# A change to a kernel

A Trainium2 kernel in Tile for eight cores. Each change is traced through the code before it is run; then its result is given, and at the end why.

## The reference

~~~python
import numpy as np
import jax
import jax.numpy as jnp
def _softmax(x, axis=-1):
    return jax.nn.softmax(x, axis=axis)
def _gelu(x):
    return jax.nn.gelu(x, approximate=True)
def _silu(x):
    return jax.nn.silu(x)
def _sigmoid(x):
    return jax.nn.sigmoid(x)
def _layernorm(x, axis=-1, eps=1e-05):
    m = jnp.mean(x, axis=axis, keepdims=True)
    v = jnp.var(x, axis=axis, keepdims=True)
    return (x - m) / jnp.sqrt(v + eps)
def _scatter_add(tgt, idx, src, axis=0):
    return tgt.at[idx].add(src)
def _segment_sum(src, seg, n):
    return jax.ops.segment_sum(src, seg, n)
kernel_name = 'mk_adj_preln_d1_adj_r2_9347f2'
def setup_float32(seed: int=0):
    np.random.seed(seed)
    _w = jnp.asarray
    def _rec_inputs():
        import jax
        import jax.numpy as jnp
        _gk = jax.random.key(0)
        x = 7.22e-05 + 1 * jax.random.normal(jax.random.fold_in(_gk, 1), (32, 256, 512), jnp.float32)
        _a = jax.random.bernoulli(jax.random.fold_in(_gk, 2), 0.0078125, (32, 256, 256))
        _a = jnp.logical_or(_a, jnp.swapaxes(_a, -1, -2))
        _a = jnp.logical_or(_a, jnp.eye(256, dtype=bool))
        _af = _a.astype(jnp.float32)
        _af = _af * jax.random.uniform(jax.random.fold_in(_gk, 3), (32, 256, 256), jnp.float32, 0.05, 4.42607)
        adj = _af
        return (x, adj)
    x, adj = _rec_inputs()
    def _L0_gnn_setup():
        import jax, jax.numpy as jnp
        import numpy as np
        NUM_HEADS = 16
        key = jax.random.key(0)
        ks = jax.random.split(key, 7)
        B, N, D = (16, 256, 512)
        return {'x': jax.random.normal(ks[0], (B, N, D), dtype=jnp.float32), 'spatial_encoding': jax.random.normal(ks[1], (B, N, N), dtype=jnp.float32), 'edge_encoding': jax.random.normal(ks[2], (B, N, N), dtype=jnp.float32), 'Wq': jax.random.normal(ks[3], (D, D), dtype=jnp.float32) * D ** (-0.5), 'Wk': jax.random.normal(ks[4], (D, D), dtype=jnp.float32) * D ** (-0.5), 'Wv': jax.random.normal(ks[5], (D, D), dtype=jnp.float32) * D ** (-0.5), 'Wo': jax.random.normal(ks[6], (D, D), dtype=jnp.float32) * D ** (-0.5)}
    _L0_gnn_all = _L0_gnn_setup()
    _L0_gnn_in = {k: v for k, v in _L0_gnn_all.items() if k in ('Wq', 'Wk', 'Wv', 'Wo')}
    del _L0_gnn_all
    return {'x': x, 'adj': adj, 'L0_gnn_Wq': _L0_gnn_in['Wq'], 'L0_gnn_Wk': _L0_gnn_in['Wk'], 'L0_gnn_Wv': _L0_gnn_in['Wv'], 'L0_gnn_Wo': _L0_gnn_in['Wo']}
def reference_float32(x, adj, L0_gnn_Wq, L0_gnn_Wk, L0_gnn_Wv, L0_gnn_Wo):
    import jax
    import jax.numpy as jnp
    def _L0_gnn_ref(x, spatial_encoding, edge_encoding, Wq, Wk, Wv, Wo):
        import jax, jax.numpy as jnp
        import numpy as np
        NUM_HEADS = 16
        B, N, D = x.shape
        H = NUM_HEADS
        hd = D // H
        scale = D ** (-0.5)
        def split_heads(t):
            return t.reshape(B, N, H, hd).transpose(0, 2, 1, 3)
        q = split_heads(x @ Wq.T)
        k = split_heads(x @ Wk.T)
        v = split_heads(x @ Wv.T)
        bias = (spatial_encoding + edge_encoding)[:, None]
        a = jnp.einsum('bhnd,bhmd->bhnm', q, k) * scale + bias
        row_nonzero = jnp.any(a != 0, axis=-1, keepdims=True)
        a = jnp.where(row_nonzero, a, -jnp.inf)
        p = jax.nn.softmax(a, axis=-1)
        p = jnp.where(jnp.isnan(p), 0.0, p)
        o = jnp.einsum('bhnm,bhmd->bhnd', p, v)
        o = o.transpose(0, 2, 1, 3).reshape(B, N, D)
        return o @ Wo.T
    h = jnp.maximum(_layernorm(x, axis=-1), 0.0)
    x = x + _L0_gnn_ref(h, adj, adj, L0_gnn_Wq, L0_gnn_Wk, L0_gnn_Wv, L0_gnn_Wo)
    return x
_drawn_inputs = setup_float32
def setup_float32(seed=0):
    import zlib
    import numpy as np
    out = dict(_drawn_inputs(seed))
    spreads = {}
    factors = {'L0_gnn_Wq': 3.433, 'L0_gnn_Wk': 3.386}
    for name, (base, spread) in spreads.items():
        noise = np.random.default_rng([zlib.crc32(name.encode()), seed]).standard_normal(out[name].shape)
        drawn = base * np.exp(spread * noise) if base else spread * noise
        out[name] = jnp.asarray(drawn.astype(out[name].dtype))
    for name, factor in factors.items():
        out[name] = (out[name] * factor).astype(out[name].dtype)
    return out
def setup_inputs():
    return {k: jnp.asarray(v).astype(jnp.bfloat16) for k, v in setup_float32(0).items()}
def reference(**inputs):
    out = reference_float32(**{k: v.astype(jnp.float32) for k, v in inputs.items()})
    return jax.tree.map(lambda v: v.astype(jnp.bfloat16), out)
~~~

## The kernel

This version passes the check below.

~~~python
from concourse import bass, mybir
from concourse.masks import make_identity
from concourse.libnrt import (
    PhysicalAddress,
    get_dma_mask_from_physical,
    logical_to_physical_core_id,
)
A = mybir.ActivationFunctionType
ALU = mybir.AluOpType
ET = mybir.EngineType
BF = mybir.dt.bfloat16
F32 = mybir.dt.float32
NB = 4
D = 512
N = 256
H = 16
SCALE = 512.0 ** -0.5
EPS = 1e-5
R_LO, R_HI = 1e-30, 1e6
BIAS_LO, BIAS_HI = 1e-30, 900.0
FLAGS = 18
def input_shard_spec():
    return {}
def _to_rank0(arm):
    base = arm.logical - arm.logical % 8
    dst = logical_to_physical_core_id(base)
    pa = PhysicalAddress.from_phys(dst, node_id=arm.node_id_4)
    return pa, get_dma_mask_from_physical(arm.pa.phys, dst)
def _arrivals(arm):
    base = arm.logical - arm.logical % 8
    masks = [
        get_dma_mask_from_physical(logical_to_physical_core_id(base + q), arm.pa.phys)
        for q in range(1, 8)
    ]
    return sum(bin(m).count("1") for m in masks)
def kernel(tc, ins, outs):
    nc = tc.nc
    x, adj, out = ins["x"], ins["adj"], outs[0]
    wq, wk, wv, wo = (ins["L0_gnn_" + n] for n in ("Wq", "Wk", "Wv", "Wo"))
    outv = out.rearrange("(r b) (c p) d -> p r b c d", b=NB, p=128)
    with (
        tc.sbuf_pool(name="const", bufs=1) as cp,
        tc.sbuf_pool(name="work", bufs=2) as wp,
        tc.sbuf_pool(name="small", bufs=4) as sp,
        tc.psum_pool(name="ps_s", bufs=2) as ps_s,
        tc.psum_pool(name="ps_o", bufs=1) as ps_o,
        tc.psum_pool(name="ps_m", bufs=3) as ps_m,
    ):
        land = [cp.tile([128, 7, D + FLAGS * (i == 7)], BF, name=f"land{i}") for i in range(8)]
        xs = [cp.tile([128, 2, D], BF, name=f"x{b}") for b in range(NB)]
        ad = [cp.tile([128, 2, N], BF, name=f"adj{b}") for b in range(NB)]
        wraw = {n: cp.tile([128, m, D], BF, name="raw_" + n) for n, m in (("q", 2), ("k", 2))}
        vpart_raw = cp.tile([128, 2, 128], BF, name="vpart_raw")
        vpart = cp.tile([128, 2, 128], BF, name="vpart")
        wvT = cp.tile([128, 4, D], BF, name="wvT")
        part_raw = cp.tile([128, 4, 128], BF, name="part_raw")
        part = cp.tile([128, 4, 128], BF, name="part")
        parts = cp.tile([128, 8, 4, 128], BF, name="parts")
        def load_w(eng, n, t, lo=0, hi=4):
            eng.dma_start(
                out=wraw[n][:, lo:hi, :],
                in_=t[lo * 128:hi * 128, :].rearrange("(c p) d -> p c d", p=128),
            )
        def load_x(eng, b, r, lo=0, hi=2):
            eng.dma_start(
                out=xs[b][:, lo:hi, :],
                in_=x[r * NB + b, lo * 128:hi * 128, :].rearrange("(c p) d -> p c d", p=128),
            )
        def load_adj(eng, b, r):
            eng.dma_start(out=ad[b][:], in_=adj[r * NB + b].rearrange("(c p) d -> p c d", p=128))
        def load_block(dst, t, r):
            d, e = r // 2 * 128, r % 2 * 256
            nc.sync.dma_start(out=dst, in_=t[e:e + 256, d:d + 128].rearrange("(c p) d -> p c d", p=128))
        def load_part(r):
            load_block(vpart_raw[:], wv, r)
            g, t, d = 2 + r // 4, (wq, wk)[r // 2 % 2], r % 2 * 256
            nc.sync.dma_start(
                out=part_raw[:, 0:2, :].rearrange("p a b -> p (a b)"), in_=t[g * 128:(g + 1) * 128, d:d + 256]
            )
            load_block(part_raw[:, 2:4, :], wo, r)
        for arm in tc.SwitchCoreId([ET.SP, ET.Activation], n=128):
            r = arm.logical % 8
            load_x(nc.sync, 0, r, 0, 1)
            load_w(nc.scalar, "q", wq, 0, 1)
            load_x(nc.sync, 0, r, 1, 2)
            load_w(nc.scalar, "k", wk, 0, 1)
            load_part(r)
            load_w(nc.sync, "q", wq, 1, 2)
            load_w(nc.scalar, "k", wk, 1, 2)
            load_adj(nc.sync, 0, r)
            load_x(nc.sync, 1, r)
        warm = cp.tile([128, D], BF, name="warm")
        nc.vector.memset(warm[:], 0.0)
        ident = cp.tile([128, 128], BF, name="ident")
        make_identity(nc, ident[:])
        half = cp.tile([128, 2, 1], F32, name="half")
        nc.gpsimd.memset(half[:], -0.5)
        nc.gpsimd.memset(land[7][:, :, D:], 1.0)
        ones = cp.tile([128, 1], BF, name="ones")
        nc.gpsimd.memset(ones[:], 1.0)
        vs = [cp.tile([128, 2, H, 33], BF, name=f"v{b}") for b in range(2)]
        for t in vs:
            nc.gpsimd.memset(t[:, :, :, 32:33], 1.0)
        wqkT = [cp.tile([128, 2, 4, 128], BF, name=f"wqkT{g}") for g in range(2)]
        def qk_weight(g, i, d):
            if g < 2:
                return wqkT[g][:, i, d, :]
            return parts[:, (g - 2) * 4 + i * 2 + d // 2, d % 2, :]
        def wo_weight(g, lo=0, hi=2):
            return parts[:, 2 * g + lo:2 * g + hi, 2:4, :].rearrange("p r a b -> p r (a b)")
        def evac(eng, dst, src):
            if eng is nc.scalar:
                eng.activation(dst, src, A.Copy)
            else:
                eng.tensor_copy(dst, src)
        def transpose_rows(dst, n, g):
            for d in range(4):
                nc.tensor.transpose(dst[:, d, :], wraw[n][:, g, d * 128:(d + 1) * 128], ident[:])
        def transpose_qk_pe(g, pool, tag):
            pt = pool.tile([128, 2, 4, 128], BF, name="pt_w", tag=tag)
            for i, n in enumerate("qk"):
                transpose_rows(pt[:, i], n, g)
            return pt
        def transpose_qk(g, eng):
            evac(eng, wqkT[g][:], transpose_qk_pe(g, ps_m, "m")[:])
        def row_stats(src, mv):
            st = sp.tile([128, 6], F32, name="st")
            nc.vector.bn_stats(st[:], src)
            nc.vector.bn_aggr(mv, st[:])
        mvs = {}
        def rsqrt(mv, n):
            rstd = sp.tile([128, n, 1], F32, name="rstd")
            nc.vector.tensor_scalar(out=rstd[:], in0=mv[:, :, 1:2], scalar1=EPS, scalar2=None, op0=ALU.add)
            nc.gpsimd.tensor_tensor(out=rstd[:], in0=rstd[:], in1=half[:, 0:n], op=ALU.pow)
            return rstd
        def layernorm_stats(b, c):
            if c == 0:
                mvs[b] = sp.tile([128, 2, 2], F32, name="mv")
            row_stats(xs[b][:, c, :], mvs[b][:, c, :])
        def layernorm(b):
            xh = wp.tile([128, 2, D], BF, name="xh")
            layernorm_stats(b, 1)
            mv = mvs[b]
            rstd = rsqrt(mv, 2)
            shift = sp.tile([128, 2, 1], F32, name="shift")
            nc.gpsimd.tensor_tensor(out=shift[:], in0=mv[:, :, 0:1], in1=rstd[:], op=ALU.mult)
            nc.gpsimd.tensor_scalar(out=shift[:], in0=shift[:], scalar1=-1.0, scalar2=None, op0=ALU.mult)
            for c in range(2):
                nc.gpsimd.tensor_scalar(
                    out=xh[:, c, :], in0=xs[b][:, c, :], scalar1=rstd[:, c, :], scalar2=shift[:, c, :],
                    op0=ALU.mult, op1=ALU.add,
                )
            return xh
        def first_layernorm():
            mvs, rstds, xhs = [], [], []
            for c in range(2):
                mv = sp.tile([128, 1, 2], F32, name="mv0")
                row_stats(xs[0][:, c, :], mv[:, 0, :])
                mvs.append(mv)
                rstds.append(rsqrt(mv, 1))
            def apply(c):
                t = wp.tile([128, D], BF, name="xh0")
                nc.vector.tensor_scalar(
                    out=t[:], in0=xs[0][:, c, :], scalar1=mvs[c][:, 0, 0:1], scalar2=rstds[c][:, 0, :],
                    op0=ALU.subtract, op1=ALU.mult,
                )
                xhs.append(t)
            apply(0)
            return xhs, lambda: apply(1)
        def h_transpose(b, xh, hT=None):
            pt = ps_m.tile([128, 4, N], BF, name="pt_h", tag="m")
            for d in range(4):
                for c in range(2):
                    nc.tensor.transpose(pt[:, d, c * 128:(c + 1) * 128], xh[:, c, d * 128:(d + 1) * 128], ident[:])
            if hT is None:
                hT = wp.tile([128, 4, N], BF, name="hT")
            nc.vector.tensor_scalar(out=hT[:], in0=pt[:], scalar1=0.0, scalar2=None, op0=ALU.max)
            return hT
        def first_h_half(c, xh, hT):
            pt = ps_m.tile([128, 4, 128], BF, name="pt_h0", tag="m")
            for d in range(4):
                nc.tensor.transpose(pt[:, d, :], xh[:, d * 128:(d + 1) * 128], ident[:])
            nc.vector.tensor_scalar(
                out=hT[:, :, c * 128:(c + 1) * 128], in0=pt[:], scalar1=0.0, scalar2=None, op0=ALU.max
            )
        def edge(b):
            pt = ps_m.tile([128, 2, N], BF, name="pt_a", tag="m")
            for m in range(2):
                for c in range(2):
                    nc.tensor.transpose(pt[:, m, c * 128:(c + 1) * 128], ad[b][:, c, m * 128:(m + 1) * 128], ident[:])
            E = wp.tile([128, 2, N], BF, name="E")
            nc.scalar.activation(E[:], pt[:], A.Exp, scale=2.0)
            return E
        def values(b, m, hT, eng=None):
            pv = ps_m.tile([128, D], F32, name="pv", tag="m")
            for d in range(4):
                nc.tensor.matmul(
                    pv[:], hT[:, d, m * 128:(m + 1) * 128], wvT[:, d, :], start=d == 0, stop=d == 3
                )
            evac(eng or (nc.scalar, nc.vector)[m], vs[b % 2][:, m, :, 0:32], pv[:].rearrange("p (h e) -> p h e", h=H))
        def first_qk_half(c, hT, pq, qk):
            cs = slice(c * 128, (c + 1) * 128)
            for i in range(2):
                for d in range(4):
                    nc.tensor.matmul(
                        pq[:, i, :], wqkT[0][:, i, d, :], hT[:, d, cs], start=d == 0, stop=d == 3
                    )
            nc.scalar.activation(qk[:, :, cs], pq[:], A.Copy)
        def qk_proj(b, g, hT, eng=None):
            pq = ps_m.tile([128, 2, N], F32, name="pq", tag="m")
            for i in range(2):
                for d in range(4):
                    nc.tensor.matmul(pq[:, i, :], qk_weight(g, i, d), hT[:, d, :], start=d == 0, stop=d == 3)
            qk = wp.tile([128, 2, N], BF, name="qk", bufs=6)
            evac(eng or nc.scalar, qk[:], pq[:])
            return qk
        def scores(qk):
            ss = [ps_s.tile([128, 2, 2, N], F32, name="s", tag="s") for _ in range(2)]
            for m in range(2):
                for h in range(4):
                    j = 32 * h
                    nc.tensor.matmul(
                        ss[h // 2][:, h % 2, m, :], qk[j:j + 32, 1, m * 128:(m + 1) * 128], qk[j:j + 32, 0, :],
                        start=True, stop=True, tile_position=(j, 0),
                    )
            ps = []
            for t in ss:
                p = wp.tile([128, 2, 2, N], BF, name="p", bufs=4)
                nc.scalar.activation(p[:], t[:], A.Exp, scale=SCALE)
                ps.append(p)
            return ps
        def scores_half(qks, c):
            ss = [ps_s.tile([128, 2, 2, 2, 128], F32, name="sh", tag="s") for _ in range(2)]
            for gi, t in enumerate(qks):
                for m in range(2):
                    for h in range(4):
                        j = 32 * h
                        nc.tensor.matmul(
                            ss[h // 2][:, h % 2, gi, m, :], t[j:j + 32, 1, m * 128:(m + 1) * 128],
                            t[j:j + 32, 0, c * 128:(c + 1) * 128], start=True, stop=True, tile_position=(j, 0),
                        )
            ps = []
            for t in ss:
                p = wp.tile([128, 2, 2, 2, 128], BF, name="p", bufs=4)
                nc.scalar.activation(p[:], t[:], A.Exp, scale=SCALE)
                ps.append(p)
            return ps
        def weight(p, E):
            pe = wp.tile([128, 2, 2, N], BF, name="pe", bufs=5)
            nc.vector.tensor_tensor(
                out=pe[:], in0=p[:], in1=E[:].unsqueeze(1).to_broadcast([128, 2, 2, N]), op=ALU.mult
            )
            return pe
        def weight_half(p, E, c):
            pe = wp.tile([128, 4, 2, 128], BF, name="pe", bufs=5)
            nc.vector.tensor_tensor(
                out=pe[:], in0=p[:].rearrange("p h g m n -> p (h g) m n"),
                in1=E[:, :, c * 128:(c + 1) * 128].unsqueeze(1).to_broadcast([128, 4, 2, 128]), op=ALU.mult,
            )
            return pe
        def attend(b, g, pr, pe, po):
            for i in range(2):
                hh = pr * 2 + i
                for c in range(2):
                    for m in range(2):
                        nc.tensor.matmul(
                            po[:, c, hh, :], pe[:, i, m, c * 128:(c + 1) * 128],
                            vs[b % 2][:, m, g * 4 + hh, :], start=m == 0, stop=m == 1,
                        )
        def attend_half(b, g, pr, pe, po):
            for i in range(2):
                for gi in range(2):
                    h = pr * 2 + i
                    for m in range(2):
                        nc.tensor.matmul(
                            po[:, gi, h, :], pe[:, i * 2 + gi, m, :], vs[b % 2][:, m, (g + gi) * 4 + h, :],
                            start=m == 0, stop=m == 1,
                        )
        rall = cp.tile([128, NB * 4, 2, 4], F32, name="rall")
        def normalize(u, po, dst):
            r = rall[:, u]
            nc.vector.reciprocal(r, po[:, :, :, 32])
            nc.vector.tensor_tensor(
                out=dst, in0=po[:, :, :, 0:32], in1=r.unsqueeze(3).to_broadcast([128, 2, 4, 32]), op=ALU.mult
            )
        asum = cp.tile([128, NB * 2], F32, name="asum")
        def bias_range(b):
            for c in range(2):
                t = wp.tile([128, N], BF, name="sq")
                nc.scalar.activation(t[:], ad[b][:, c, :], A.Square, accum_out=asum[:, 2 * b + c:2 * b + c + 1])
        sane = cp.tile([128, 2], F32, name="sane")
        def inside(out, v, lo, hi):
            n = v.shape[1]
            a1 = sp.tile([128, 64], F32, name="a1")
            nc.vector.tensor_scalar(out=a1[:, 0:n], in0=v, scalar1=lo, scalar2=None, op0=ALU.is_ge)
            nc.vector.scalar_tensor_tensor(
                out=a1[:, 0:n], in0=v, scalar=hi, in1=a1[:, 0:n], op0=ALU.is_le, op1=ALU.mult
            )
            nc.vector.tensor_reduce(out=out, in_=a1[:, 0:n], axis=mybir.AxisListType.X, op=ALU.min)
        def rows(u0, u1):
            return rall[:, u0:u1].rearrange("p u c h -> p (u c h)")
        def check_bias():
            inside(sane[:, 0:1], asum[:], BIAS_LO, BIAS_HI)
        def check_early():
            s2 = sp.tile([128, 1], F32, name="s2")
            inside(s2[:], rows(0, 8), R_LO, R_HI)
            nc.vector.tensor_tensor(out=sane[:, 1:2], in0=sane[:, 0:1], in1=s2[:], op=ALU.mult)
        def check_middle(dst):
            s3 = sp.tile([128, 1], F32, name="s3")
            inside(s3[:], rows(8, 14), R_LO, R_HI)
            nc.vector.tensor_tensor(out=dst, in0=sane[:, 1:2], in1=s3[:], op=ALU.mult)
        def check_late(dst):
            v = rows(14, 16)
            ge = sp.tile([128, 16], F32, name="ge")
            nc.vector.tensor_scalar(out=ge[:], in0=v, scalar1=R_LO, scalar2=None, op0=ALU.is_ge)
            nc.vector.scalar_tensor_tensor(
                out=dst, in0=v, scalar=R_HI, in1=ge[:], op0=ALU.is_le, op1=ALU.mult
            )
        def o_transpose(osb, c, oT):
            pt = ps_m.tile([128, 4, 128], BF, name="pt_o", tag="m")
            for g in range(4):
                nc.tensor.transpose(pt[:, g, :], osb[:, c, g, :], ident[:])
            nc.vector.tensor_copy(oT[:, c], pt[:])
        def project(b, c, oT, res, how):
            py = ps_m.tile([128, D], F32, name="py", tag="m")
            if how == "pe":
                nc.tensor.matmul(py[:], ident[:], xs[b][:, c, :], start=True, stop=False)
            for g in range(4):
                nc.tensor.matmul(
                    py[:], oT[:, c, g, :], wo_weight(g), start=g == 0 and how != "pe", stop=g == 3
                )
            if how == "dve":
                nc.vector.tensor_tensor(out=res, in0=py[:], in1=xs[b][:, c, :], op=ALU.add)
            elif how == "pe":
                evac(nc.scalar, res, py[:])
            else:
                y = wp.tile([128, D], F32, name="y")
                evac(nc.scalar, y[:], py[:])
                nc.gpsimd.tensor_tensor(out=res, in0=y[:], in1=xs[b][:, c, :], op=ALU.add)
        sent = []
        def deliver(cc, i, res):
            b, c = divmod(i, 2)
            sent.append(res)
            for arm in tc.SwitchCoreId([ET.Pool, ET.SP], n=128):
                r = arm.logical % 8
                if r == 0:
                    cc.wait_inc(cc.sems[i], _arrivals(arm), acquire=[land[i][:]])
                    nc.sync.dma_start(out=outv[:, 0, b, c, :], in_=res[:, 0:D])
                    nc.sync.dma_start(out=outv[:, 1:8, b, c, :], in_=land[i][:, :, 0:D])
                else:
                    pa, mask = _to_rank0(arm)
                    cc.remote_dma(
                        land[i][:, r - 1, :], res[:], remote_sem=cc.sems[i],
                        pid=pa.pnc, routing_id=pa.rid, dma_engine_mask=mask, local_sem=cc.sems[10],
                    )
        def slow_batch(i):
            xb = cp.tile([128, 2, D], BF, name="s_x")
            nc.sync.dma_start(out=xb[:], in_=x[bass.ds(i, 1)].rearrange("o (c p) d -> p (o c) d", p=128))
            ab = cp.tile([128, 2, N], BF, name="s_adj")
            nc.sync.dma_start(out=ab[:], in_=adj[bass.ds(i, 1)].rearrange("o (c p) d -> p (o c) d", p=128))
            bias = cp.tile([128, 2, N], F32, name="s_bias")
            nc.vector.tensor_scalar(out=bias[:], in0=ab[:], scalar1=2.0, scalar2=None, op0=ALU.mult)
            xn = cp.tile([128, 2, D], BF, name="s_xh")
            mv = sp.tile([128, 2, 2], F32, name="s_mv", bufs=1)
            for c in range(2):
                row_stats(xb[:, c, :], mv[:, c, :])
            rstd = rsqrt(mv, 2)
            for c in range(2):
                nc.vector.tensor_scalar(
                    out=xn[:, c, :], in0=xb[:, c, :], scalar1=mv[:, c, 0:1], scalar2=rstd[:, c, :],
                    op0=ALU.subtract, op1=ALU.mult,
                )
            ht = cp.tile([128, 4, N], BF, name="s_hT")
            h_transpose(0, xn, ht)
            v = cp.tile([128, 2, D], BF, name="s_v")
            for m in range(2):
                pv = ps_m.tile([128, D], F32, name="pv", tag="m")
                for d in range(4):
                    nc.tensor.matmul(
                        pv[:], ht[:, d, m * 128:(m + 1) * 128], wvT[:, d, :], start=d == 0, stop=d == 3
                    )
                nc.vector.tensor_copy(v[:, m, :], pv[:])
            o = cp.tile([128, 2, 4, 128], BF, name="s_o")
            ot = cp.tile([128, 2, 4, 128], BF, name="s_oT")
            for g in range(4):
                qkg = qk_proj(0, g, ht)
                for k in range(2):
                    heads = [(i, c) for i in range(2) for c in range(2)]
                    s_ = ps_s.tile([128, 2, 2, N], F32, name="s_s", tag="s")
                    for i, c in heads:
                        j = 64 * k + 32 * i
                        nc.tensor.matmul(
                            s_[:, i, c, :], qkg[j:j + 32, 0, c * 128:(c + 1) * 128], qkg[j:j + 32, 1, :],
                            start=True, stop=True, tile_position=(j, 0),
                        )
                    a = wp.tile([128, 2, 2, N], F32, name="s_a")
                    nc.vector.scalar_tensor_tensor(
                        out=a[:], in0=s_[:], scalar=SCALE, in1=bias[:].unsqueeze(1).to_broadcast([128, 2, 2, N]),
                        op0=ALU.mult, op1=ALU.add,
                    )
                    top = sp.tile([128, 4, 2, 2], F32, name="s_top")
                    nc.vector.tensor_reduce(
                        out=top[:, 0], in_=a[:], axis=mybir.AxisListType.X, op=ALU.max, negate=True
                    )
                    nc.vector.tensor_reduce(
                        out=top[:, 1], in_=a[:], axis=mybir.AxisListType.X, op=ALU.max,
                        apply_absolute_value=True,
                    )
                    w = wp.tile([128, 2, 2, N], BF, name="s_p")
                    for i, c in heads:
                        nc.scalar.activation(
                            w[:, i, c, :], a[:, i, c, :], A.Exp, bias=top[:, 0, i, c:c + 1], scale=1.0,
                            accum_out=top[:, 2, i, c:c + 1],
                        )
                    nc.vector.reciprocal(top[:, 3], top[:, 2])
                    nc.vector.scalar_tensor_tensor(
                        out=top[:, 3], in0=top[:, 1], scalar=0.0, in1=top[:, 3], op0=ALU.is_gt, op1=ALU.mult
                    )
                    pt = ps_m.tile([128, 2, 2, 2, 128], BF, name="s_pt", tag="m")
                    for i, c in heads:
                        for m in range(2):
                            nc.tensor.transpose(pt[:, i, c, m, :], w[:, i, c, m * 128:(m + 1) * 128], ident[:])
                    wt = wp.tile([128, 2, 2, 2, 128], BF, name="s_wt")
                    nc.vector.tensor_copy(wt[:], pt[:])
                    po = ps_o.tile([128, 2, 2, 32], F32, name="s_po", tag="o")
                    for i, c in heads:
                        j = g * 128 + 64 * k + 32 * i
                        for m in range(2):
                            nc.tensor.matmul(
                                po[:, i, c, :], wt[:, i, c, m, :], v[:, m, j:j + 32], start=m == 0, stop=m == 1
                            )
                    nc.vector.tensor_tensor(
                        out=o[:, :, g, 64 * k:64 * k + 64].rearrange("p c (i e) -> p i c e", i=2), in0=po[:],
                        in1=top[:, 3].unsqueeze(3).to_broadcast([128, 2, 2, 32]), op=ALU.mult,
                    )
            for c in range(2):
                o_transpose(o, c, ot)
                py = ps_m.tile([128, D], F32, name="py", tag="m")
                for g in range(4):
                    nc.tensor.matmul(py[:], ot[:, c, g, :], wo_weight(g), start=g == 0, stop=g == 3)
                y = wp.tile([128, D], BF, name="s_y")
                nc.vector.tensor_tensor(out=y[:], in0=py[:], in1=xb[:, c, :], op=ALU.add)
                nc.sync.dma_start(
                    out=out[bass.ds(i, 1), c * 128:(c + 1) * 128, :].rearrange("o p d -> p (o d)"), in_=y[:]
                )
        hT, E, qk, xh, p, pe, po, osb, oT = {}, {}, {}, {}, {}, {}, {}, {}, {}
        py = {}
        cc = None
        def f_ln0(b):
            layernorm_stats(b, 0)
        def f_ln(b):
            xh[b] = layernorm(b)
        def f_h(b):
            hT[b] = h_transpose(b, xh[b])
        def f_e(b):
            E[b] = edge(b)
        def f_qk(b, g, eng=None):
            qk[b, g] = qk_proj(b, g, hT[b], eng)
        def f_arrived(i, t):
            cc.wait_inc(cc.sems[i], arrive[i], acquire=[t[:]])
        def f_v(b, m, eng=None):
            values(b, m, hT[b], eng)
        def f_ot(b, c):
            if c == 0:
                oT[b] = wp.tile([128, 2, 4, 128], BF, name="oT")
            o_transpose(osb[b], c, oT[b])
        def f_out(b, c, how="dve"):
            res = wp.tile([128, D], BF, name="res", bufs=8)
            project(b, c, oT[b], res[:], how)
            deliver(cc, b * 2 + c, res)
        def last_ot(gs):
            b = NB - 1
            pt = ps_m.tile([128, 2, 128], BF, name="pt_l", tag="m")
            for g in gs:
                nc.tensor.transpose(pt[:, g % 2, :], osb[b][:, 1, g, :], ident[:])
            nc.vector.tensor_copy(oT[b][:, 1, gs[0]:gs[0] + 2, :], pt[:])
        def last_mm(gs):
            b = NB - 1
            if gs[0] == 0:
                for k in range(2):
                    py[k] = ps_m.tile([128, 256], F32, name=f"py{k}", tag="m")
            for k in range(2):
                cols = slice(k * 256, (k + 1) * 256)
                if gs[0] == 0:
                    nc.tensor.matmul(py[k][:], ident[:], xs[b][:, 1, cols], start=True, stop=False)
                for g in gs:
                    nc.tensor.matmul(py[k][:], oT[b][:, 1, g, :], wo_weight(g, k, k + 1), start=False, stop=g == 3)
        FULL = 4 * (NB - 1)
        U = 4 * NB
        def f_s(u):
            if u < FULL:
                p[u] = scores(qk[divmod(u, 4)])
            else:
                c, g = (u - FULL) // 2, (u - FULL) % 2 * 2
                p[u] = scores_half([qk[NB - 1, g], qk[NB - 1, g + 1]], c)
        def f_w(u, i):
            if u < FULL:
                t = weight(p[u][i], E[u // 4])
            else:
                t = weight_half(p[u][i], E[NB - 1], (u - FULL) // 2)
            pe.setdefault(u, []).append(t)
        def f_p(u, pool=ps_o, tag="o"):
            if u < FULL:
                b, g = divmod(u, 4)
                po = pool.tile([128, 2, 4, 33], F32, name="po", tag=tag)
                if g == 0:
                    osb[b] = wp.tile([128, 2, 4, 128], BF, name="osb")
                for i in range(2):
                    attend(b, g, i, pe[u][i], po)
                dst = osb[b][:, :, g, :].rearrange("p c (h e) -> p c h e", h=4)
            else:
                b, c, g = NB - 1, (u - FULL) // 2, (u - FULL) % 2 * 2
                po = pool.tile([128, 2, 4, 33], F32, name="po", tag=tag)
                if u == FULL:
                    osb[b] = wp.tile([128, 2, 4, 128], BF, name="osb")
                for i in range(2):
                    attend_half(b, g, i, pe[u][i], po)
                dst = osb[b][:, c, g:g + 2, :].rearrange("p g (h e) -> p g h e", h=4)
            normalize(u, po, dst)
        def f_check():
            check_middle(res[:, D:D + 1])
        prog = {}
        S, W, P = (lambda u: (f_s, u)), (lambda u, i: (f_w, u, i)), (lambda u: (f_p, u))
        prog[0] = [S(0), (f_qk, 0, 1, nc.vector), (f_arrived, 8, wvT), (f_v, 0, 0), W(0, 0), W(0, 1)]
        prog[1] = [S(1), (f_v, 0, 1), W(1, 0), (f_arrived, 9, parts), (f_qk, 0, 2), P(0), W(1, 1)]
        zeroth = {u: [] for u in range(16)}
        first, second = {u: [] for u in range(16)}, {u: [] for u in range(16)}
        first[2] = [(f_h, 1), (f_qk, 0, 3), (f_e, 1)]
        second[2] = [(f_ln0, 2)]
        second[3] = [(f_v, 1, 0), (f_ln, 2)]
        for b in range(1, NB):
            u = 4 * b
            first[u] = [(f_v, b, 1)]
            if b + 1 < NB:
                zeroth[u + 1] = [(f_ot, b - 1, 0), (f_ot, b - 1, 1)]
                second[u + 1] = [(f_h, b + 1), (f_out, b - 1, 0)]
                second[u + 2] = [(f_out, b - 1, 1)]
                first[u + 2] = [(f_e, b + 1)]
                second[u + 3] = [(f_v, b + 1, 0)]
                if b + 2 < NB:
                    second[u + 2].append((f_ln0, b + 2))
                    second[u + 3].append((f_ln, b + 2))
        for b, u in enumerate((4, 5, 8, 9)):
            second[u].append((bias_range, b))
        second[10].append((check_bias,))
        second[11].append((check_early,))
        for u in range(2, U):
            prog[u] = [S(u)] + zeroth[u] + [P(u - 1)] + first[u] + [W(u, 0), W(u, 1)]
            if u + 2 < FULL + 2:
                prog[u].append((f_qk, *divmod(u + 2, 4)))
            prog[u] += second[u]
        prog[12] = [
            S(12), (f_qk, 3, 2), W(12, 0), P(11), (f_qk, 3, 3), W(12, 1), (f_ot, 2, 0), (f_ot, 2, 1),
        ]
        prog[13] = [S(13), (f_v, 3, 1), (f_out, 2, 0, "pe"), W(13, 0), W(13, 1)]
        prog[14] = [S(14), P(12), (f_p, 13, ps_m, "m"), (f_out, 2, 1, "pe"), W(14, 0), W(14, 1), (f_check,)]
        prog[15] = [S(15), (f_ot, 3, 0), P(14), W(15, 0), W(15, 1), (f_out, 3, 0, "pe"), (last_ot, (0, 1))]
        with (
            tc.collective(replica_groups=[list(range(8))], shared_outs=[t[:] for t in land] + [wvT[:], parts[:]], sems=11) as cc,
            tc.manual_schedule(engines={ET.PE, ET.Activation, ET.DVE, ET.Pool}),
        ):
            wps = ps_m.tile([128, D], F32, name="wps", tag="m")
            for _ in range(7):
                nc.tensor.matmul(wps[:], warm[:, 0:128], warm[:], start=True, stop=True)
            arrive = {}
            def broadcast(i, dst, src):
                arrive[i] = cc.remote_dma_broadcast_einops(
                    dst, src, remote_sem=cc.sems[i], repeat="R p f -> S p R f",
                )
            def blocks(src, dst, name):
                pt = ps_m.tile([128, 4, 128], BF, name=name, tag="m")
                n = src.shape[1]
                for k in range(n):
                    nc.tensor.transpose(pt[:, k, :], src[:, k, :], ident[:])
                return pt[:, 0:n, :]
            xh0, rest = first_layernorm()
            pt0 = ps_s.tile([128, 2, 4, 128], BF, name="pt_w", tag="s")
            transpose_rows(pt0[:, 0], "q", 0)
            ptv = blocks(vpart_raw, vpart, "pt_v")
            transpose_rows(pt0[:, 1], "k", 0)
            evac(nc.scalar, wqkT[0][:, 0], pt0[:, 0])
            evac(nc.vector, vpart[:], ptv)
            rest()
            broadcast(
                8, wvT[:].rearrange("p d (r f) -> p (d r) f", r=2), vpart[:].rearrange("p a b -> p (a b)")
            )
            evac(nc.scalar, wqkT[0][:, 1], pt0[:, 1])
            ptp = blocks(part_raw, part, "pt_p")
            evac(nc.scalar, part[:], ptp)
            broadcast(9, parts[:].rearrange("p r a b -> p r (a b)"), part[:].rearrange("p a b -> p (a b)"))
            hT[0] = wp.tile([128, 4, N], BF, name="hT")
            first_h_half(0, xh0[0], hT[0])
            pt1 = transpose_qk_pe(1, ps_o, "o")
            first_h_half(1, xh0[1], hT[0])
            f_e(0)
            evac(nc.vector, wqkT[1][:], pt1[:])
            for t in (ad[1], xs[2], ad[2], xs[3], ad[3]):
                nc.vector.memset(t[:, 0, 0:1], 0.0)
            for arm in tc.SwitchCoreId([ET.SP], n=128):
                r = arm.logical % 8
                load_adj(nc.sync, 1, r)
                for b in (2, 3):
                    load_x(nc.sync, b, r)
                    load_adj(nc.sync, b, r)
            qk[0, 0] = wp.tile([128, 2, N], BF, name="qk", bufs=6)
            for c in range(2):
                first_qk_half(c, hT[0], ps_s.tile([128, 2, 128], F32, name="pq0", tag="s"), qk[0, 0])
            f_ln0(1)
            f_ln(1)
            res = wp.tile([128, D + FLAGS], BF, name="res_last", bufs=1)
            nc.gpsimd.memset(res[:, D:D + 2], 1.0)
            for u in range(U):
                for f, *args in prog[u]:
                    f(*args)
            f_p(U - 1)
            last_mm((0, 1))
            last_ot((2, 3))
            check_late(res[:, D + 2:])
            last_mm((2, 3))
            evac(nc.scalar, res[:, 0:256], py[0][:])
            evac(nc.vector, res[:, 256:D], py[1][:])
            deliver(cc, 7, res)
            for arm in tc.SwitchCoreId([ET.Pool], n=128):
                if arm.logical % 8:
                    _, mask = _to_rank0(arm)
                    cc.wait_inc(cc.sems[10], 8 * bin(mask).count("1"), block_collective=True,
                                acquire_for_writing=[t[:] for t in sent])
            least = sp.tile([128, 2], F32, name="least")
            nc.vector.tensor_reduce(out=least[:, 0:1], in_=land[7][:, :, D:], axis=mybir.AxisListType.XY, op=ALU.min)
            nc.vector.tensor_reduce(out=least[:, 1:2], in_=res[:, D:], axis=mybir.AxisListType.X, op=ALU.min)
            bad = sp.tile([128, 1], BF, name="bad")
            nc.vector.tensor_scalar(out=bad[:], in0=least[:, 0:1], scalar1=least[:, 1:2], scalar2=0.5,
                                    op0=ALU.mult, op1=ALU.is_lt)
            cnt = ps_o.tile([1, 1], F32, name="cnt", tag="o")
            nc.tensor.matmul(cnt[:], bad[:], ones[:], start=True, stop=True)
            count = sp.tile([1, 1], mybir.dt.int32, name="count")
            nc.vector.tensor_copy(count[:], cnt[:])
        reg = nc.values_load(
            count[:], min_val=0, max_val=128,
            skip_runtime_bounds_check_because="the value only chooses a branch",
        )
        with tc.If(reg > 0):
            with tc.For_i(0, 32) as i:
                slow_batch(i)
~~~

## The check

Each version is built for the chip and then run in the instruction-level simulator with its race detector on. The run must end, and the outputs must be finite and agree with the reference within bounds. A version can fail by a data race, a semaphore race, a deadlock, NaN or inf, wrong values, a read of memory that it has not written, or a refusal by the build. The simulator fills memory that was never written with NaN and refuses most reads of bytes that still belong to an earlier tile. Tile gives a tile its slot at its first write; tiles of one tag take their slots in the order in which the code first writes them, while other ready work may be reordered; a deadlock over slots is found when the kernel is built. The race detector takes semaphore waits and drains, with what follows from them, as order. Queue order serves between TensorE's matmuls and transposes, except in the row-tile case below; on another engine it does not order a compute instruction's write after an earlier compute instruction's read, whatever the distance. It also counts as data races, when nothing orders them, two engines on one PSUM bank and 32-partition quadrant, reads included; two matmuls from different row tiles of one tiling mode into one bank and quadrant; and two Pool instructions in which different Q7 cores both read or both write the same 16 partitions, the cores being counted from each operand's start partition. A wait on an engine's compute instruction covers its earlier compute instructions. Most reads of SBUF or PSUM bytes last written under another tensor's name are refused, padding included.

## Change 1, to the kernel above

~~~diff
--- before.py
+++ after.py
@@ -16,7 +16,7 @@
 H = 16
 SCALE = 512.0 ** -0.5
 EPS = 1e-5
-R_LO, R_HI = 1e-30, 1e6
+R_LO, R_HI = 10.0, 1e6
 BIAS_LO, BIAS_HI = 1e-30, 900.0
 FLAGS = 18
 def input_shard_spec():
~~~

### Trace

1. The diff has one hunk: `R_LO, R_HI = 1e-30, 1e6` becomes `10.0, 1e6`. It touches no buffer, bank, tag, shape or semaphore. `R_LO` is an immediate in `inside(s2[:], rows(0, 8), R_LO, R_HI)`, in `check_middle`, and in `check_late`'s `scalar1=R_LO` with `op0=ALU.is_ge`.

2. What does the comparison see? `normalize` writes `rall[:, u]` as the reciprocal of `po[:, :, :, 32]`, and column 32 of `vs` is 1.0. So the value is 1/sum over 256 keys of exp(score) times exp(2*adj). The adjacency is nonnegative, so each second factor is at least 1. With q and k entries around 2.4, a 32-term dot has spread near 33; times 0.0442 gives about 1.45. A sum is then in the hundreds or more, so r is far below 10, whereas a value of at least 10 needs a sum of at most 0.1.

3. The flags by hand: `check_early` gives s2 = 0, so `sane[:, 1:2]` = 0; `check_middle` puts 0 in `res[:, D]`; `check_late` puts zeros in 16 columns. `res[:, D:D+2]` was set to 1.0, and column D+1 stays 1. `least[:, 1:2]` is 0 on every core. On ranks 1 to 7 `land[7]` holds its memset 1.0 flags; on rank 0 it holds the received zeros. The product is 0, below 0.5, so `bad` = 1 on 128 partitions and `count` = 128, within `max_val=128`. `tc.If(reg > 0)` is taken on every core, so the result now rests on `slow_batch`.

4. Are the slow path's weights present? `qk_weight` takes `wqkT` for g = 0, 1 and `parts` for g = 2, 3. `wo_weight` takes `parts`; values take `wvT`. `f_arrived` acquires sems 8 and 9 on each core in prog[0] and prog[1], well before the branch. `ident` and `half` are local constants. All have writers under those names.

5. Do trips i = 0, 15 and 31 cover the output? Each loads `x[i]` and `adj[i]`, and stores `out[i]` in two halves of 128 rows. All 32 batches are written, whatever the rank. Loop trips are separated by the full barrier at the back edge.

6. Do the score matmuls collide in PSUM? `s_` is [128,2,2,256] F32, 4 KiB, two banks: i = 0 in the first, i = 1 in the second. For k = 0, j is 0 and 32, so row tiles 0 and 32 go to separate banks; for k = 1, j is 64 and 96, likewise. Both c of one i share a row tile. `qk` rows j:j+32 match `tile_position=(j, 0)`.

7. Softmax: `a` = s*SCALE + 2*adj. `top[:, 0]` is the negated maximum, used as the exp bias; `accum_out` fills `top[:, 2]` per (i, c); `top[:, 3]` is its reciprocal masked by abs max > 0. `s_pt` is 2*2*2*128*2 = 2048 bytes, one bank, holding probabilities with keys on partitions.

8. Do the `s_po` groups clear one another? Each (i, c) finishes m = 0, 1 before the next starts. The Trainium skill's PSUM page says a starting matmul clears bits over the bank, not data, so closed groups keep their sums. Head columns j = g*128 + 64k + 32i run 0 to 480, and the destination `64 * k:64 * k + 64` rearranged to p i c e matches.

9. Layernorm, relu, projection and residual: `row_stats` then `rsqrt(mv, 2)` with `half[:, 0:2]`; `h_transpose` applies max 0; `py` plus `xb` is stored. This is the reference's formula, with bf16 rounding only at the operands, so accuracy resembles the fast path.

10. Could the stores to `out` race with rank 0's `outv` stores? Both are traced SP DMAs on the same DRAM tensor; the Trainium skill's DMA page says the queue does not order them. They are Tile accesses to one tensor, whose write-after-write dependence gets a semaphore wait. How it is carried out across the branch is not printed. Other ranks write their own `out`.

11. PSUM and SBUF slots inside the branch are traced whether or not it runs, so the build meets the same allocation. Only the runtime path is new; its length, 32 trips, is finite.

12. Weighing: the certain effect is that the fallback recomputes all batches. Its arithmetic closes against the reference. The riskiest new access is the `out[bass.ds(i, 1)...]` store after the fast path's stores, closed by the dependence tracking of step 10. The forecast is a slow but correct run.

Verdict before the run: it passes the check (chance of passing: 84 in 100).

### Result

The version gave wrong values.

~~~text
AssertionError: relative error 2.358636e-01 > 2e-2
assert 0.23586356932016134 < 0.02
~~~

## Trying a fix

The message gives a relative error of 2.358636e-01 against 2e-2. `R_LO` = 10.0 zeroes the flags, so `slow_batch` recomputes every batch; its formulas agree with the reference. Its order is the likely fault: it stands outside `tc.manual_schedule`, which held PE order for the fast path. In `qk_proj` the q and k groups share the one bank of `pq`, in disjoint columns. If k's d = 0 matmul were issued between q's d = 0 and d = 1, its `start` would clear q's bits, and on the chip q's d = 1 would overwrite the d = 0 product. The four groups of `s_po` would likewise lose m = 0 if they were interleaved. Step 8 assumed program order. Each such group can be given its own PSUM tile, since live tiles never share a bank; the shared `qk_proj` stays untouched for the ordered fast path.

~~~diff
--- before.py
+++ after.py
@@ -384,5 +384,10 @@
             ot = cp.tile([128, 2, 4, 128], BF, name="s_oT")
             for g in range(4):
-                qkg = qk_proj(0, g, ht)
+                qkg = wp.tile([128, 2, N], BF, name="qk", bufs=6)
+                for i in range(2):
+                    pq = ps_m.tile([128, N], F32, name="s_pq", tag="m")
+                    for d in range(4):
+                        nc.tensor.matmul(pq[:], qk_weight(g, i, d), ht[:, d, :], start=d == 0, stop=d == 3)
+                    nc.scalar.activation(qkg[:, i, :], pq[:], A.Copy)
                 for k in range(2):
                     heads = [(i, c) for i in range(2) for c in range(2)]
@@ -423,15 +428,16 @@
                     wt = wp.tile([128, 2, 2, 2, 128], BF, name="s_wt")
                     nc.vector.tensor_copy(wt[:], pt[:])
-                    po = ps_o.tile([128, 2, 2, 32], F32, name="s_po", tag="o")
                     for i, c in heads:
-                        j = g * 128 + 64 * k + 32 * i
+                        e = 64 * k + 32 * i
+                        j = g * 128 + e
+                        po = ps_o.tile([128, 32], F32, name="s_po", tag="o")
                         for m in range(2):
                             nc.tensor.matmul(
-                                po[:, i, c, :], wt[:, i, c, m, :], v[:, m, j:j + 32], start=m == 0, stop=m == 1
+                                po[:], wt[:, i, c, m, :], v[:, m, j:j + 32], start=m == 0, stop=m == 1
                             )
-                    nc.vector.tensor_tensor(
-                        out=o[:, :, g, 64 * k:64 * k + 64].rearrange("p c (i e) -> p i c e", i=2), in0=po[:],
-                        in1=top[:, 3].unsqueeze(3).to_broadcast([128, 2, 2, 32]), op=ALU.mult,
-                    )
+                        nc.vector.tensor_scalar(
+                            out=o[:, c, g, e:e + 32], in0=po[:], scalar1=top[:, 3, i, c:c + 1], scalar2=None,
+                            op0=ALU.mult,
+                        )
             for c in range(2):
                 o_transpose(o, c, ot)
~~~

Every accumulating tile of `slow_batch` then holds one group whose matmuls write the same bytes and so stay in order; no other start can fall in its bank. Tags "m" and "o" keep 3 and 1 bufs and "qk" keeps its 6, so no space is added. Tile "o" now cycles per head and half, each released by its own DVE read. The risk is that the wrong values have another origin, since the emitted order is not shown. Chance of passing: 80 in 100.

The patched version gave wrong values.

~~~text
AssertionError: relative error 2.358636e-01 > 2e-2
assert 0.23586356932016134 < 0.02
~~~

### A second try, on top of the first

The error is the same to the last digit, 2.358636e-01, so the first cause was wrong: PSUM grouping changed no value. The fault is a Python name. `slow_batch(i)` takes the trip index as `i`, loads `x[bass.ds(i, 1)]` and `adj[bass.ds(i, 1)]` with it, then rebinds `i` in `for i, c in heads:`. At the store, `out[bass.ds(i, 1), ...]` sees the constant 1. All 32 trips store to batch 1, which ends as batch 31's result; the other 31 keep the correct fast rows. One unrelated batch in 32 gives about sqrt(2/32) = 0.25, near the message. `R_LO` = 10.0 exposed this by taking the branch; step 5 missed it. The repair must keep the trip index under a name that no inner loop rebinds, in both loads and the store.

~~~diff
--- before.py
+++ after.py
@@ -354,9 +354,9 @@
                         pid=pa.pnc, routing_id=pa.rid, dma_engine_mask=mask, local_sem=cc.sems[10],
                     )
-        def slow_batch(i):
+        def slow_batch(batch):
             xb = cp.tile([128, 2, D], BF, name="s_x")
-            nc.sync.dma_start(out=xb[:], in_=x[bass.ds(i, 1)].rearrange("o (c p) d -> p (o c) d", p=128))
+            nc.sync.dma_start(out=xb[:], in_=x[bass.ds(batch, 1)].rearrange("o (c p) d -> p (o c) d", p=128))
             ab = cp.tile([128, 2, N], BF, name="s_adj")
-            nc.sync.dma_start(out=ab[:], in_=adj[bass.ds(i, 1)].rearrange("o (c p) d -> p (o c) d", p=128))
+            nc.sync.dma_start(out=ab[:], in_=adj[bass.ds(batch, 1)].rearrange("o (c p) d -> p (o c) d", p=128))
             bias = cp.tile([128, 2, N], F32, name="s_bias")
             nc.vector.tensor_scalar(out=bias[:], in0=ab[:], scalar1=2.0, scalar2=None, op0=ALU.mult)
@@ -448,5 +448,5 @@
                 nc.vector.tensor_tensor(out=y[:], in0=py[:], in1=xb[:, c, :], op=ALU.add)
                 nc.sync.dma_start(
-                    out=out[bass.ds(i, 1), c * 128:(c + 1) * 128, :].rearrange("o p d -> p (o d)"), in_=y[:]
+                    out=out[bass.ds(batch, 1), c * 128:(c + 1) * 128, :].rearrange("o p d -> p (o d)"), in_=y[:]
                 )
         hT, E, qk, xh, p, pe, po, osb, oT = {}, {}, {}, {}, {}, {}, {}, {}, {}
~~~

Nothing in `slow_batch` or its helpers rebinds `batch`, so trip n loads batch n and stores batch n, and all 32 batches come from the fallback whose arithmetic was traced. The store now has a register-held offset, as the loads already had. The new risk is its order after the fast stores to `out`, and any numeric slip in the fallback that only batch 1 could show before. Both look small. Chance of passing: 92 in 100.

The patched version passed the check.

The run confirms that the rename cures the fault, with `R_LO` = 10.0 kept; it was not run on a chip. The first try's hunks remain, and no run shows them needed. They add order: with one buffer, each `s_po` group waits for the previous group's DVE read. "The other 31 keep the correct fast rows" holds for rank 0's `out` alone, since the fast path stores to `out` on no other rank. "PSUM grouping changed no value" claims too much: only batch 31's fallback values stood in `out`. No other printed place stores by a rebound trip index.

## Why change 1 failed

The deciding rule is Python scoping, and it comes from the code. A `for` statement assigns its targets in the enclosing function and leaves them bound to their last values; a list comprehension has its own scope, so `heads` alone would have done no harm. Before the change the flags held and the branch was not taken. A chip would be harmed too: the wrong address is built into the program (not run).

The trace in hindsight. Step 5 went wrong: "Each loads `x[i]` and `adj[i]`, and stores `out[i]` in two halves of 128 rows." Its next claim, "All 32 batches are written, whatever the rank", is false for the same reason. Step 6 even used "i = 0" and "i = 1" as head indices from the same function, without noticing that the name was reused. Running `slow_batch` by hand for trip 0 down to its last statement would have shown it.

Step 12's "the fallback recomputes all batches" is true of the computing, but its forecast of "a slow but correct run" is false: every result is stored to `out[1]`. It named the `out[bass.ds(i, 1)...]` store as the riskiest access, but asked only about its order, not its address.

Steps 2 and 3 on the branch, step 4 on the weights, and the formulas in steps 7 and 9 fit the patched version. Step 8's shared `s_po` bank is no longer in that version. Its first replacement left the error unchanged to the last digit, which speaks against lost partial sums in the one batch stored. The store order asked about in step 10 drew no report.

To carry over. When a change makes a previously untaken branch run, trace that branch's Python names as well as its arithmetic: check that no `for` target or other assignment in the same function rebinds a name before a later use that needs the old value.
